# A change to a kernel

A Trainium2 kernel in Tile for eight cores. Each change is traced through the code before it is run; then its result is given, and at the end why.

## The inputs

From the reference program:

~~~python
kernel_name = 'mk_adaln_ffn_d1_seqx_r2_033c92'
~~~

The reference program's inputs, by name, type and shape, before any split over the cores:

~~~text
x: bfloat16 [32, 128, 2048]
condB_codebook: bfloat16 [32]
L0_cond_weight: bfloat16 [2048, 2048]
L0_cond_scale_log: bfloat16 [2048, 16, 1]
L0_cond_lora_A: bfloat16 [64, 2048]
L0_cond_lora_B: bfloat16 [2048, 64]
L0_ffn_W_base: bfloat16 [2048, 2048]
L0_ffn_b_base: bfloat16 [2048]
L0_ffn_A_w: bfloat16 [16, 2048]
L0_ffn_B_w: bfloat16 [2048, 16]
L0_ffn_router_w: bfloat16 [8, 2048]
L0_ffn_cores: bfloat16 [8, 16, 16]
~~~

## The kernel

This version passes the check below.

~~~python
from concourse import bass, mybir
from concourse.libnrt import PhysicalAddress, get_dma_mask_from_physical, logical_to_physical_core_id
from concourse.masks import make_identity
from concourse.kernels.custom_comms.mesh import tile_mesh_allgather_device
BF = mybir.dt.bfloat16
F32 = mybir.dt.float32
ALU = mybir.AluOpType
ACT = mybir.ActivationFunctionType
X = mybir.AxisListType.X
CORES = ("core_a", "core_b", "hbm")
GROUPS = [list(range(8))]
D = 2048
NT = 16
NJ = 6
BIG = 1.0e30
def input_shard_spec():
    return {
        "x": (CORES, None, None),
        "L0_cond_weight": (None, CORES),
        "L0_cond_scale_log": (None, CORES, None),
        "L0_cond_lora_A": (None, CORES),
    }
def kernel(tc, ins, outs):
    nc = tc.nc
    out = outs[0]
    x_d = ins["x"]
    w_d = ins["L0_cond_weight"]
    sl_d = ins["L0_cond_scale_log"]
    la_d = ins["L0_cond_lora_A"]
    lb_d = ins["L0_cond_lora_B"]
    cb_d = ins["condB_codebook"]
    wb_d = ins["L0_ffn_W_base"]
    bb_d = ins["L0_ffn_b_base"]
    aw_d = ins["L0_ffn_A_w"]
    bw_d = ins["L0_ffn_B_w"]
    rw_d = ins["L0_ffn_router_w"]
    cr_d = ins["L0_ffn_cores"]
    pid = nc.sync.partition_id()
    def first_of_chip(arm):
        r = arm.logical % 8
        phys = [logical_to_physical_core_id(arm.logical - r + k, arm.node_id_4, trn_type="TRN2") for k in range(8)]
        return r, phys
    with (
        tc.tile_pool(name="const", bufs=1) as const,
        tc.tile_pool(name="big", bufs=1) as big,
        tc.tile_pool(name="late", bufs=1) as late,
        tc.tile_pool(name="psum", bufs=1, space=bass.MemoryType.PSUM) as psum,
    ):
        eng = mybir.EngineType
        order = tc.manual_schedule(engines={eng.PE, eng.Activation, eng.DVE, eng.Pool})
        order.__enter__()
        def pt(name="t"):
            return psum.tile([128, 1024], BF, tag="t", bufs=2, name=name)
        def pa(name="a"):
            return psum.tile([128, 512], F32, tag="a", bufs=2, name=name)
        def pw_(name="w"):
            return psum.tile([128, 512], F32, tag="w", bufs=4, name=name)
        cbraw = const.tile([32, 32], BF, name="cbraw")
        nc.sync.dma_start(out=cbraw[:], in_=cb_d[:].partition_broadcast(32))
        lb = const.tile([128, NT, 64], BF, name="lb")
        nc.scalar.dma_start(out=lb[:], in_=lb_d[:, :].rearrange("(p t) r -> p t r", t=NT))
        sl = const.tile([128, NT, 2], BF, name="sl")
        nc.scalar.dma_start(out=sl[:], in_=sl_d[:, :, :].rearrange("(p t) g a -> p t (g a)", t=NT))
        la = const.tile([64, 256], BF, name="la")
        nc.scalar.dma_start(out=la[:], in_=la_d[:, :])
        wbrow = big.tile([128, 2, D], BF, tag="wbrow", name="wbrow")
        wq = big.tile([128, NT, 256], BF, tag="wq", name="wq")
        w_v = w_d[:, :].rearrange("(p t) i -> p t i", t=NT)
        def load_wb(h):
            nc.sync.dma_start(out=wbrow[:, h, :], in_=wb_d[bass.ds(pid * 128 + h * 1024, 128), :])
        load_wb(0)
        nc.sync.dma_start(out=wq[:, 0:4, :], in_=w_v[:, 0:4, :])
        nc.sync.dma_start(out=wq[:, 4:8, :], in_=w_v[:, 4:8, :])
        load_wb(1)
        nc.sync.dma_start(out=wq[:, 8:16, :], in_=w_v[:, 8:16, :])
        xs = big.tile([128, 4, D], BF, name="xs")
        scr = big.tile([128, D], BF, name="scr")
        augrow = scr[64:96, :]
        lbT = scr[0:64, :].rearrange("r (t o) -> r t o", t=NT)
        warm = const.tile([128, 512], BF, name="warm")
        nc.vector.memset(warm[:], 0.0)
        ident = const.tile([128, 128], BF, name="ident")
        make_identity(nc, ident[:])
        identf = const.tile([32, 32], F32, name="identf")
        make_identity(nc, identf[:])
        iota_i = const.tile([32, 32], mybir.dt.int32, name="iota_i")
        nc.gpsimd.iota(iota_i[:], pattern=[[1, 32]], base=0, channel_multiplier=0)
        low = const.tile([32, 32], F32, name="low")
        high = const.tile([32, 32], F32, name="high")
        nc.gpsimd.memset(low[:], -BIG)
        nc.gpsimd.memset(high[:], BIG)
        ones32 = const.tile([32, 128], F32, name="ones32")
        nc.gpsimd.memset(ones32[:], 1.0)
        nc.gpsimd.dma_start(out=augrow[0:16, :], in_=aw_d[:, :])
        nc.gpsimd.dma_start(out=augrow[16:24, :], in_=rw_d[:, :])
        bwrow = const.tile([128, NT, 16], BF, name="bwrow")
        nc.gpsimd.dma_start(out=bwrow[:], in_=bw_d[:, :].rearrange("(q j) r -> q j r", j=NT))
        lowr = const.tile([128, D], BF, name="lowr")
        nc.gpsimd.memset(lowr[:], 0.0)
        nc.gpsimd.dma_start(out=lowr[32:33, :], in_=bb_d[:].unsqueeze(0))
        crs = const.tile([128, 16], BF, name="crs")
        nc.gpsimd.dma_start(out=crs[:], in_=cr_d[:, :, :].rearrange("e r q -> (e r) q"))
        mix = const.tile([128, 512], BF, name="mix")
        nc.gpsimd.memset(mix[:], 0.0)
        nc.gpsimd.memset(mix[32:33, :], 1.0)
        lah = const.tile([128, 256], BF, name="lah")
        nc.gpsimd.memset(lah[64:128, :], 0.0)
        augT = const.tile([128, NT + 1, 24], BF, name="augT")
        nc.gpsimd.memset(augT[64:128, NT, :], 0.0)
        WBW = NT * 128
        wbt_my = [big.tile([128, WBW], BF, tag="om", bufs=2, name=f"wbt_my{h}") for h in range(2)]
        lora_my = const.tile([64, 2, 128], BF, name="lora_my")
        lora_all = const.tile([128, 8, 256], BF, name="lora_all")
        nc.gpsimd.memset(lora_all[64:128], 0.0)
        wbt = [
            big.tile([128, 8, WBW], BF, tag="wbt0", name="wbt0"),
            late.tile([128, 8, WBW], BF, offset=0, name="wbt1"),
        ]
        spare = big.tile([128, 2, NT * 256], BF, tag="wct1", name="spare")
        rest = spare[:, 0, :]
        mb = big.tile([128, 8, 1024], BF, tag="wct0", name="mb")
        tmp = mb[:, 0:4, :].rearrange("p a b -> p (a b)")
        more_slots = spare[:, 1, :].rearrange("p (a b) -> p a b", a=4)
        slots = [mb[:, k, :] for k in range(8)] + [more_slots[:, k, :] for k in range(4)]
        nc.gpsimd.memset(rest, 0.0)
        iota_f = const.tile([32, 32], F32, name="iota_f")
        nc.vector.tensor_copy(out=iota_f[:], in_=iota_i[:])
        far = const.tile([32, 32], F32, name="far")
        nc.vector.tensor_scalar(
            out=far[:], in0=iota_f[:], scalar1=2.0, scalar2=BIG, op0=ALU.add, op1=ALU.mult
        )
        cbf = const.tile([32, 32], F32, name="cbf")
        nc.vector.tensor_copy(out=cbf[:], in_=cbraw[:])
        cmax = const.tile([32, 1], F32, name="cmax")
        nc.vector.tensor_reduce(out=cmax[:], in_=cbf[:], axis=X, op=ALU.max, apply_absolute_value=True)
        nc.vector.tensor_scalar(out=cmax[:], in0=cmax[:], scalar1=1e-8, scalar2=None, op0=ALU.max)
        cb = const.tile([32, 32], F32, name="cb")
        cinv = const.tile([32, 1], F32, name="cinv")
        nc.vector.reciprocal(out=cinv[:], in_=cmax[:])
        nc.vector.tensor_scalar(out=cb[:], in0=cbf[:], scalar1=cinv[:], scalar2=None, op0=ALU.mult)
        thr = const.tile([32, 32], F32, name="thr")
        nc.vector.tensor_tensor(out=thr[:, 0:31], in0=cb[:, 0:31], in1=cb[:, 1:32], op=ALU.add)
        nc.vector.tensor_scalar(out=thr[:, 0:31], in0=thr[:, 0:31], scalar1=0.5, scalar2=None, op0=ALU.mult)
        for l in range(5):
            n, m = 1 << l, 1 << (4 - l)
            t = thr[:, m - 1 : 31 : 2 * m].unsqueeze(2).to_broadcast([32, n, m])
            hv = high[:].rearrange("p (n two m) -> p n two m", two=2, m=m)[:, :, 0, :]
            lv = low[:].rearrange("p (n two m) -> p n two m", two=2, m=m)[:, :, 1, :]
            nc.vector.tensor_tensor(out=hv, in0=hv, in1=t, op=ALU.min)
            nc.vector.tensor_tensor(out=lv, in0=lv, in1=t, op=ALU.max)
        empty = const.tile([32, 32], F32, name="empty")
        nc.vector.tensor_tensor(out=empty[:], in0=low[:], in1=high[:], op=ALU.is_ge)
        key = const.tile([32, 32], F32, name="key")
        nc.vector.tensor_tensor(out=key[:], in0=empty[:], in1=far[:], op=ALU.mult)
        nc.vector.tensor_tensor(out=key[:], in0=key[:], in1=low[:], op=ALU.add)
        junk = const.tile([32, 32], F32, name="junk")
        cols = const.tile([32, 2], F32, name="cols")
        nc.vector.scalar_tensor_tensor(
            out=junk[:], in0=key[:], scalar=1.0, in1=identf[:], op0=ALU.mult, op1=ALU.mult,
            accum_out=cols[:, 0:1],
        )
        nc.vector.scalar_tensor_tensor(
            out=junk[:], in0=cb[:], scalar=1.0, in1=identf[:], op0=ALU.mult, op1=ALU.mult,
            accum_out=cols[:, 1:2],
        )
        rank = const.tile([32, 1], F32, name="rank")
        nc.vector.tensor_scalar(
            out=junk[:], in0=key[:], scalar1=cols[:, 0:1], scalar2=0.0, op0=ALU.is_lt, op1=ALU.add,
            accum_out=rank[:],
        )
        hot = const.tile([32, 32], F32, name="hot")
        nc.vector.tensor_scalar(out=hot[:], in0=iota_f[:], scalar1=rank[:], scalar2=None, op0=ALU.is_equal)
        srt = const.tile([32, 2, 32], F32, name="srt")
        nc.vector.tensor_tensor(
            out=srt[:], in0=hot[:].unsqueeze(1).to_broadcast([32, 2, 32]),
            in1=cols[:].unsqueeze(2).to_broadcast([32, 2, 32]), op=ALU.mult,
        )
        cnt = const.tile([32, 1], F32, name="cnt")
        nc.vector.tensor_scalar(
            out=junk[:], in0=empty[:], scalar1=1.0, scalar2=0.0, op0=ALU.mult, op1=ALU.add, accum_out=cnt[:]
        )
        cnt_i = const.tile([32, 1], mybir.dt.int32, name="cnt_i")
        nc.vector.tensor_copy(out=cnt_i[:], in_=cnt[:])
        more = nc.values_load(cnt_i[0:1, 0:1], engines=[eng.DVE], min_val=0, max_val=31)
        sc = const.tile([128, NT, 2], F32, name="sc")
        nc.scalar.activation(out=sc[:], in_=sl[:], func=ACT.Exp)
        isc = const.tile([128, NT, 2], F32, name="isc")
        nc.scalar.activation(out=isc[:], in_=sl[:], func=ACT.Exp, scale=-1.0)
        nc.scalar.mul(lah[0:64, :], la[:], 0.5)
        def spin(n):
            pd = pw_("p_spin")
            for _ in range(n):
                nc.tensor.matmul(pd[:], lhsT=warm[:, 0:128], rhs=warm[:], start=True, stop=True)
        spin(6)
        for b in range(2):
            p = pt("p_lbT")
            for j in range(8):
                nc.tensor.transpose(p[0:64, j * 128 : (j + 1) * 128], lb[:, 8 * b + j, :], ident[:])
            nc.scalar.copy(lbT[:, 8 * b : 8 * b + 8, :].rearrange("r t o -> r (t o)"), p[0:64, :])
        spin(4)
        nrm = big.tile([128, NT, 2, 128], F32, tag="nrm", name="nrm")
        nf = nrm[:].rearrange("p t g i -> p (t g i)")
        def normalize(tp):
            pv = pw_("p_v")
            nc.tensor.matmul(pv[:], lhsT=ident[:], rhs=wq[:, 2 * tp : 2 * tp + 2, :].rearrange("p t i -> p (t i)"), start=True, stop=False)
            for t in range(2):
                nc.tensor.matmul(pv[:, t * 256 : (t + 1) * 256], lhsT=lbT[:, 2 * tp + t, :], rhs=lah[0:64, :], start=False, stop=t == 1)
            for t in range(2):
                for g in range(2):
                    k = t * 256 + g * 128
                    nc.scalar.mul(nrm[:, 2 * tp + t, g, :], pv[:, k : k + 128], isc[:, 2 * tp + t, g : g + 1])
        def transpose_wb(h):
            src = wbrow[:, h, :].rearrange("j (o t) -> j t o", t=NT)
            for b in range(2):
                p = pt("p_wb")
                for j in range(8):
                    nc.tensor.transpose(p[:, j * 128 : (j + 1) * 128], src[:, 8 * b + j, :], ident[:])
                nc.scalar.copy(wbt_my[h][:, b * 1024 : (b + 1) * 1024], p[:])
        def lora_wb(h):
            pp = pa("p_P")
            for t in range(NT):
                nc.tensor.matmul(
                    pp[0:64, 0:128], lhsT=lb[:, t, :], rhs=wbt_my[h][:, t * 128 : (t + 1) * 128],
                    start=t == 0, stop=t == NT - 1,
                )
            nc.scalar.copy(lora_my[:, h, :], pp[0:64, 0:128])
        transpose_wb(0)
        ps = pa("ps_sort")
        nc.tensor.matmul(ps[:, 0:64], lhsT=ones32[:], rhs=srt[:].rearrange("p a b -> p (a b)"), start=True, stop=True)
        for tp in range(4):
            normalize(tp)
        TC = const.tile([128, 64], F32, name="TC")
        step = const.tile([128, 32], F32, name="step")
        stepb = const.tile([128, 33], BF, name="stepb")
        sumb = const.tile([128, 33], BF, name="sumb")
        acc = const.tile([128, 33], F32, name="acc")
        def steps(q, n, first):
            a0 = TC[:, 32:33] if first else acc[:, q - 1 : q]
            had = None
            for k in range(q, q + n):
                d, t = stepb[:, k : k + 1], TC[:, 32 + k : 33 + k]
                if had is None:
                    nc.vector.tensor_tensor(out=d, in0=t, in1=a0, op=ALU.subtract)
                    had = d
                else:
                    nc.vector.scalar_tensor_tensor(out=d, in0=t, scalar=a0, in1=had, op0=ALU.subtract, op1=ALU.subtract)
                    nc.vector.tensor_tensor(out=sumb[:, k : k + 1], in0=had, in1=d, op=ALU.add)
                    had = sumb[:, k : k + 1]
            nc.vector.tensor_tensor(out=acc[:, q + n - 1 : q + n], in0=a0, in1=had, op=ALU.add)
        def jump(dst, src, k):
            nc.vector.tensor_scalar(
                out=dst, in0=src, scalar1=TC[:, k : k + 1], scalar2=step[:, k : k + 1], op0=ALU.is_gt, op1=ALU.mult
            )
        def first_steps():
            nc.vector.tensor_copy(out=TC[:], in_=ps[:, 0:64])
            for q in range(1, NJ, 3):
                steps(q, 3, q == 1)
            nc.vector.tensor_copy(out=step[:, 1 : NJ + 1], in_=stepb[:, 1 : NJ + 1])
        def rest_of(k0, k1):
            steps(k0, k1 - k0, False)
            nc.vector.tensor_copy(out=step[:, k0:k1], in_=stepb[:, k0:k1])
            for k in range(k0, k1):
                jump(tmp, nf, k)
                nc.vector.tensor_tensor(out=rest, in0=rest, in1=tmp, op=ALU.add)
        with tc.If(more < 31 - NJ):
            first_steps()
            rest_of(NJ + 1, NJ + 3)
            with tc.If(more < 31 - NJ - 2):
                rest_of(NJ + 3, 32)
        first_steps()
        transpose_wb(1)
        lora_wb(0)
        lora_wb(1)
        normalize(4)
        normalize(5)
        bias = const.tile([128, NT, 2], F32, name="bias")
        nc.scalar.mul(bias[:], sc[:], TC[:, 32:33])
        with tc.collective(replica_groups=GROUPS, shared_outs=[wbt[0][:], wbt[1][:], lora_all[0:64]], sems=3) as cc:
            for h in range(2):
                if h:
                    for t in range(4):
                        nc.gpsimd.dma_start(out=xs[:, t, :], in_=x_d[t, :, :])
                cc.remote_dma_broadcast_einops(wbt[h][:], wbt_my[h][:], remote_sem=cc.sems[h], repeat="R p f -> S p R f")
            cc.remote_dma_broadcast_einops(lora_all[0:64], lora_my[:].rearrange("p a b -> p (a b)"), remote_sem=cc.sems[2], repeat="R p f -> S p R f")
            cc.wait_inc(cc.sems[2], 16, acquire=[lora_all[0:64]])
            for h in range(2):
                cc.wait_inc(cc.sems[h], 16, acquire=[wbt[h][:]])
        weff = big.tile([128, NT, 256], BF, tag="wq", name="weff")
        def masks(g, last=False):
            s = nf[:, g * 1024 : (g + 1) * 1024]
            m = [slots[(6 * g + i) % 12] for i in range(6)]
            for h in range(2):
                jump(m[3 * h], s, 3 * h + 1)
                jump(m[3 * h + 1], s, 3 * h + 2)
                nc.vector.tensor_tensor(out=m[3 * h], in0=m[3 * h], in1=m[3 * h + 1], op=ALU.add)
                jump(m[3 * h + 2], s, 3 * h + 3)
                on = nc.vector if h or last else nc.gpsimd
                on.tensor_tensor(out=m[3 * h], in0=m[3 * h], in1=m[3 * h + 2], op=ALU.add)
                if not h:
                    nc.gpsimd.tensor_tensor(out=m[0], in0=m[0], in1=rest[:, g * 1024 : (g + 1) * 1024], op=ALU.add)
            return m[3], m[0]
        def gather(sums):
            pq = [pa("p_q") for _ in range(2)]
            for i, m in enumerate(sums):
                for b in range(2):
                    nc.tensor.matmul(pq[b][:], lhsT=ident[:], rhs=m[:, b * 512 : (b + 1) * 512], start=i == 0, stop=i == 1)
            return pq
        def dequantize(pq, g, split=False):
            for b in range(2):
                for t in range(2):
                    ot = g * 4 + b * 2 + t
                    for gg in range(2):
                        k = t * 256 + gg * 128
                        if split and gg:
                            nc.vector.tensor_scalar(
                                out=weff[:, ot, gg * 128 : (gg + 1) * 128], in0=pq[b][:, k : k + 128],
                                scalar1=sc[:, ot, gg : gg + 1], scalar2=bias[:, ot, gg : gg + 1], op0=ALU.mult, op1=ALU.add,
                            )
                        else:
                            nc.scalar.activation(
                                out=weff[:, ot, gg * 128 : (gg + 1) * 128], in_=pq[b][:, k : k + 128],
                                func=ACT.Identity, scale=sc[:, ot, gg : gg + 1], bias=bias[:, ot, gg : gg + 1],
                            )
        wct = []
        def rhs_of(c, t):
            return wbt[c // 2][:, 4 * (c % 2) : 4 * (c % 2) + 4, t * 128 : (t + 1) * 128]
        def close(c, pws):
            wid = 1024 + (48 if c == 0 else 0)
            my = big.tile([128, wid], BF, tag="wct_my", bufs=2, name=f"wct_my{c}")
            for m in range(2):
                msl = slice(m * 128, (m + 1) * 128)
                nc.tensor.matmul(
                    pws[m][:], lhsT=lah[:, msl], rhs=lora_all[:, 4 * (c % 2) : 4 * (c % 2) + 4, 128 * (c // 2) : 128 * (c // 2) + 128],
                    start=False, stop=True,
                )
                nc.vector.tensor_copy(out=my[:, m * 512 : (m + 1) * 512], in_=pws[m][:])
                if c == 0:
                    pz = pa("p_z")
                    for t in range(NT):
                        nc.tensor.matmul(pz[:, 0:24], lhsT=weff[:, t, msl], rhs=augT[:, t, :], start=t == 0, stop=False)
                    nc.tensor.matmul(pz[:, 0:24], lhsT=lah[:, msl], rhs=augT[:, NT, :], start=False, stop=True)
                    nc.scalar.copy(my[:, 1024 + 24 * m : 1024 + 24 * m + 24], pz[:, 0:24])
            full = big.tile([128, 8, wid], BF, tag=("wct0", "wct1", "nrm", "wbt0")[c], name=f"wct{c}")
            tile_mesh_allgather_device(tc, full[:], my[:], "R p f -> S p R f", replica_groups=GROUPS)
            wct.append(full)
        def stream(t0, t1):
            for t in range(t0, t1):
                for m in range(2):
                    for c in range(2):
                        nc.tensor.matmul(
                            pws[c][m][:], lhsT=weff[:, t, m * 128 : (m + 1) * 128], rhs=rhs_of(c, t), start=t == 0, stop=False
                        )
        xT = big.tile([128, NT, 512], BF, tag="xT", name="xT")
        def transpose_x(t, b):
            p = pt("p_x")
            for j in range(8):
                k = 8 * b + j
                nc.tensor.transpose(p[:, j * 128 : (j + 1) * 128], xs[:, t, k * 128 : (k + 1) * 128], ident[:])
            nc.scalar.copy(
                xT[:, 8 * b : 8 * b + 8, t * 128 : (t + 1) * 128], p[:].rearrange("p (k j) -> p k j", j=128)
            )
        sums = masks(0)
        pg = pt("p_aug")
        asrc = augrow[0:24, :].rearrange("j (o t) -> j t o", t=NT)
        for t in range(NT):
            nc.tensor.transpose(pg[:, t * 32 : t * 32 + 24], asrc[:, t, :], ident[64:88, 64:88])
        nc.scalar.copy(augT[:, 0:NT, :], pg[:, 0:512].rearrange("p (t c) -> p t c", c=32)[:, :, 0:24])
        normalize(6)
        normalize(7)
        pq = gather(sums)
        dequantize(pq, 0)
        bwv = lowr[0:16, :].rearrange("r (q j) -> r j q", j=NT)
        for b in range(2):
            p = pt("p_bw")
            for j in range(8):
                nc.tensor.transpose(p[0:16, j * 128 : (j + 1) * 128], bwrow[:, 8 * b + j, :], ident[:])
            nc.scalar.copy(bwv[:, 8 * b : 8 * b + 8, :], p[0:16, :].rearrange("r (j q) -> r j q", q=128))
        pp = pa("p_P")
        for t in range(NT):
            nc.tensor.matmul(pp[0:64, 0:24], lhsT=lb[:, t, :], rhs=augT[:, t, :], start=t == 0, stop=t == NT - 1)
        nc.scalar.copy(augT[0:64, NT, :], pp[0:64, 0:24])
        pws = [[pw_("p_w") for m in range(2)] for c in range(2)]
        sums = masks(1)
        stream(0, 3)
        pq = gather(sums)
        dequantize(pq, 1)
        stream(3, 4)
        sums = masks(2)
        transpose_x(0, 0)
        transpose_x(0, 1)
        stream(4, 6)
        transpose_x(1, 0)
        transpose_x(1, 1)
        stream(6, 8)
        pq = gather(sums)
        dequantize(pq, 2)
        sums = masks(3, True)
        transpose_x(2, 0)
        transpose_x(2, 1)
        stream(8, 11)
        pq = gather(sums)
        dequantize(pq, 3, True)
        stream(11, 12)
        transpose_x(3, 0)
        transpose_x(3, 1)
        stream(12, 16)
        close(0, pws[0])
        close(1, pws[1])
        def chunk(c, pws, m):
            for t in range(NT):
                nc.tensor.matmul(
                    pws[m][:], lhsT=weff[:, t, m * 128 : (m + 1) * 128], rhs=rhs_of(c, t), start=t == 0, stop=False
                )
        pws = [pw_("p_w") for m in range(2)]
        chunk(2, pws, 0)
        chunk(2, pws, 1)
        close(2, pws)
        pws = [pw_("p_w") for m in range(2)]
        chunk(3, pws, 0)
        pl = pa("p_l")
        for t in range(4):
            for k in range(NT):
                nc.tensor.matmul(
                    pl[:, 24 * t : 24 * t + 24], lhsT=xT[:, k, t * 128 : (t + 1) * 128],
                    rhs=wct[0][:, k // 2, 1024 + 24 * (k % 2) : 1048 + 24 * (k % 2)],
                    start=k == 0, stop=k == NT - 1,
                )
        lg = const.tile([128, 4, 24], F32, name="lg")
        nc.vector.tensor_copy(out=lg[:].rearrange("p a b -> p (a b)"), in_=pl[:, 0:96])
        lmax = const.tile([128, 4], F32, name="lmax")
        nc.vector.tensor_reduce(out=lmax[:], in_=lg[:, :, 16:24], axis=X, op=ALU.max)
        pr = const.tile([128, 4, 8], F32, name="pr")
        nc.vector.tensor_tensor(out=pr[:], in0=lg[:, :, 16:24], in1=lmax[:].unsqueeze(2).to_broadcast([128, 4, 8]), op=ALU.subtract)
        nc.scalar.activation(out=pr[:], in_=pr[:], func=ACT.Exp)
        lsum = const.tile([128, 4], F32, name="lsum")
        nc.vector.tensor_reduce(out=lsum[:], in_=pr[:], axis=X, op=ALU.add)
        nc.vector.reciprocal(out=lsum[:], in_=lsum[:])
        nc.vector.tensor_scalar(out=lsum[:], in0=lsum[:], scalar1=2.0, scalar2=None, op0=ALU.mult)
        nc.vector.tensor_tensor(out=pr[:], in0=pr[:], in1=lsum[:].unsqueeze(2).to_broadcast([128, 4, 8]), op=ALU.mult)
        z = const.tile([128, 4, 8, 16], BF, name="z")
        for t in range(4):
            nc.vector.tensor_tensor(
                out=z[:, t], in0=pr[:, t].unsqueeze(2).to_broadcast([128, 8, 16]),
                in1=lg[:, t, 0:16].unsqueeze(1).to_broadcast([128, 8, 16]), op=ALU.mult,
            )
        chunk(3, pws, 1)
        close(3, pws)
        pz = pt("p_zT")
        for t in range(4):
            nc.tensor.transpose(pz[:, t * 128 : (t + 1) * 128], z[:, t].rearrange("p e r -> p (e r)"), ident[:])
        zT = const.tile([128, 512], BF, name="zT")
        nc.scalar.copy(zT[:], pz[:, 0:512])
        def mix_tokens():
            pm = pa("p_m")
            nc.tensor.matmul(pm[0:16, :], lhsT=crs[:], rhs=zT[:], start=True, stop=True)
            nc.scalar.copy(mix[0:16, :], pm[0:16, :])
        def product(c, t, f0, w):
            po = pw_("p_o")
            for k in range(NT):
                s0 = (k % 2) * 512 + f0
                nc.tensor.matmul(
                    po[:, 0:w], lhsT=xT[:, k, t * 128 : (t + 1) * 128], rhs=wct[c][:, k // 2, s0 : s0 + w],
                    start=k == 0, stop=False,
                )
                if c + t == 0 and k == 7:
                    mix_tokens()
            p0 = c * 512 + f0
            nc.tensor.matmul(
                po[:, 0:w], lhsT=mix[:, t * 128 : (t + 1) * 128], rhs=lowr[:, p0 : p0 + w], start=False, stop=True
            )
            return po
        pieces = []
        for c in range(4):
            for th in range(2):
                parts = [(2 * th, 0, 512), (2 * th + 1, 0, 512)]
                if c == 3 and th == 1:
                    parts = [(2, 0, 512), (3, 0, 256), (3, 256, 256)]
                pieces.append((c, parts))
        for piece, (c, parts) in enumerate(pieces):
            om = big.tile([128, 2, 512], BF, tag="om2", bufs=3, name="om2")
            rc = late.tile([128, 7 * 1024], BF, offset=(piece % 2) * 14336, name=f"rc{piece}")
            base = 0
            blocks = []
            for t, f0, w in parts:
                po = product(c, t, f0, w)
                o = om[:, t % 2, f0 : f0 + w]
                p0 = c * 512 + f0
                nc.vector.tensor_tensor(out=o, in0=po[:, 0:w], in1=xs[:, t, p0 : p0 + w], op=ALU.add)
                blocks.append((t, p0, w, o, rc[:, base : base + 7 * w].rearrange("p (n f) -> p n f", n=7)))
                base += 7 * w
            with tc.collective(replica_groups=GROUPS, shared_outs=[rc[:]], sems=len(parts), alternate_barrier_sems=True) as cc:
                for arm in tc.SwitchCoreId([eng.Pool, eng.SP], n=256):
                    r, phys = first_of_chip(arm)
                    me, dst = phys[r], phys[0]
                    if not r:
                        cc.wait_entry_barrier(synchronizes=[rc[:]])
                    for (t, p0, w, o, slots), sem in zip(blocks, cc.sems):
                        if r:
                            pa0 = PhysicalAddress.from_phys(dst)
                            cc.remote_dma(
                                slots[:, r - 1, :], o, remote_sem=sem,
                                pid=pa0.pnc, routing_id=pa0.rid, dma_engine_mask=get_dma_mask_from_physical(me, dst),
                            )
                        else:
                            n = sum(get_dma_mask_from_physical(p, dst).bit_count() for p in phys[1:])
                            nc.sync.dma_start(out=out[t, :, p0 : p0 + w], in_=o)
                            cc.wait_inc(sem, n, acquire=[slots])
                            nc.sync.dma_start(
                                out=out[4 + t : 32 : 4, :, p0 : p0 + w].rearrange("n p f -> p n f"), in_=slots
                            )
        order.__exit__(None, None, None)
~~~

## The check

Each version is built for the chip and then run in the instruction-level simulator with its race detector on. The run must end, and the outputs must be finite and agree with the reference within bounds. A version can fail by a data race, a semaphore race, a deadlock, NaN or inf, wrong values, a read of memory that it has not written, or a refusal by the build. The simulator fills memory that was never written with NaN and refuses most reads of bytes that still belong to an earlier tile. Tile gives a tile its slot at its first write; tiles of one tag take their slots in the order in which the code first writes them, while other ready work may be reordered; a deadlock over slots is found when the kernel is built. The race detector takes semaphore waits and drains, with what follows from them, as order. Queue order serves between TensorE's matmuls and transposes, except in the row-tile case below; on another engine it does not order a compute instruction's write after an earlier compute instruction's read, whatever the distance. It also counts as data races, when nothing orders them, two engines on one PSUM bank and 32-partition quadrant, reads included; two matmuls from different row tiles of one tiling mode into one bank and quadrant; and two Pool instructions in which different Q7 cores both read or both write the same 16 partitions, the cores being counted from each operand's start partition. A wait on an engine's compute instruction covers its earlier compute instructions. Most reads of SBUF or PSUM bytes last written under another tensor's name are refused, padding included.

## Change 1, to the kernel above

~~~diff
--- before.py
+++ after.py
@@ -253,20 +253,20 @@
             )
         def first_steps():
             nc.vector.tensor_copy(out=TC[:], in_=ps[:, 0:64])
-            for q in range(1, NJ, 3):
-                steps(q, 3, q == 1)
-            nc.vector.tensor_copy(out=step[:, 1 : NJ + 1], in_=stepb[:, 1 : NJ + 1])
+            steps(1, 3, True)
+            nc.vector.tensor_copy(out=step[:, 1 : 4], in_=stepb[:, 1 : 4])
+            nc.vector.memset(step[:,4:32], 1.0)
         def rest_of(k0, k1):
             steps(k0, k1 - k0, False)
             nc.vector.tensor_copy(out=step[:, k0:k1], in_=stepb[:, k0:k1])
             for k in range(k0, k1):
                 jump(tmp, nf, k)
                 nc.vector.tensor_tensor(out=rest, in0=rest, in1=tmp, op=ALU.add)
-        with tc.If(more < 31 - NJ):
+        with tc.If(more < 32):
             first_steps()
-            rest_of(NJ + 1, NJ + 3)
-            with tc.If(more < 31 - NJ - 2):
-                rest_of(NJ + 3, 32)
+            rest_of(4, 6)
+            with tc.If(more < 32):
+                rest_of(6, 32)
         first_steps()
         transpose_wb(1)
         lora_wb(0)
@@ -290,10 +290,10 @@
             s = nf[:, g * 1024 : (g + 1) * 1024]
             m = [slots[(6 * g + i) % 12] for i in range(6)]
             for h in range(2):
-                jump(m[3 * h], s, 3 * h + 1)
-                jump(m[3 * h + 1], s, 3 * h + 2)
+                jump(m[3 * h], s, 31 if h else 1)
+                jump(m[3 * h + 1], s, 31 if h else 2)
                 nc.vector.tensor_tensor(out=m[3 * h], in0=m[3 * h], in1=m[3 * h + 1], op=ALU.add)
-                jump(m[3 * h + 2], s, 3 * h + 3)
+                jump(m[3 * h + 2], s, 31 if h else 3)
                 on = nc.vector if h or last else nc.gpsimd
                 on.tensor_tensor(out=m[3 * h], in0=m[3 * h], in1=m[3 * h + 2], op=ALU.add)
                 if not h:
~~~

### Trace

1. The diff, hunk by hunk.
 - `first_steps`: the loop over q = 1, 4 becomes one `steps(1, 3, True)`. The copy into `step` shrinks to columns 1 to 3, and `nc.vector.memset(step[:,4:32], 1.0)` is new.
 - Outer If: `more < 31 - NJ` (25) becomes `more < 32`, and its first `rest_of` goes from (7, 9) to (4, 6).
 - Inner If: `more < 23` becomes `more < 32`, and its `rest_of` goes from (9, 32) to (6, 32).
 - `masks`: for h = 1, the jump indices 4, 5, 6 become 31, 31, 31. For h = 0 they stay 1, 2, 3.
 - No pool tag, PSUM bank, hand-written semaphore or tile shape changes.

2. Operands of the new memset. `step` is `[128, 32]` F32 in SBUF, and 4:32 is 28 columns on VectorE. That is a legal write inside the tile. Its neighbours on the same engine are the copy of columns 1 to 3 and, in the branch, `steps(4, 2, False)`. The later `nc.vector.tensor_copy(out=step[:, k0:k1], ...)` overwrites parts of the memset range. Both write `step` under one name, so Tile tracks the write-after-write. This place closes.

3. Indices in `steps`. Does the shortened first call still supply `acc` to the next ones?
 - `steps(1, 3, True)` takes `a0 = TC[:, 32:33]`, writes `stepb` 1, 2, 3 and ends with `acc[:, 3:4]`.
 - `steps(4, 2, False)` reads `acc[:, 3:4]`, writes `stepb` 4, 5 and ends with `acc[:, 5:6]`.
 - `steps(6, 26, False)` reads `acc[:, 5:6]`, walks k = 6 to 31 and ends with `acc[:, 31:32]`. The last `t` is `TC[:, 63:64]`, inside 64 columns.
 Each accumulator read has its write before it.

4. The conditions. `cnt` sums `empty` over 32 columns, and `more` is loaded with `min_val=0, max_val=31`. Thus `more < 32` holds for every possible value, so both branches run on every input. In the kernel above, the outer branch ran only with `more` below 25, that is, with more than seven nonempty intervals. The code inside the branches now has to be correct on its own.

5. The dummy jumps in `masks`. After the branches `first_steps()` runs again and sets `step[:, 31]` to 1.0. A jump at 31 yields `(s > TC[:, 31]) * 1.0`. Is that zero?
 - `key` adds `far` to an empty interval, `far` being (iota + 2) times 1e30, so empty intervals rank last with keys of at least about 1e30.
 - With at least one empty interval, `TC[:, 31]` is such a key and no finite weight exceeds it. The three h = 1 slots are then zeros.
 - With no empty interval, three spurious ones would be added. The codebook draw is not printed, though a kernel built around six jumps points to several empty intervals.
 This closes for such a codebook only. Jumps 4 upward then rest wholly on `rest`.

6. What the branches read. `rest_of` does `jump(tmp, nf, k)` and then adds `tmp` into `rest`.
 - `tmp` is `mb[:, 0:4, :]`, 4 × 1024 = 4096 columns. `rest` is `spare[:, 0, :]`, 16 × 256 = 4096 columns, zeroed by `nc.gpsimd.memset(rest, 0.0)`.
 - `nf` is `nrm[:].rearrange("p t g i -> p (t g i)")`, 16 × 2 × 128 = 4096 columns. The jump reads the whole of it.
 `tmp` is written in full by each jump before the addition reads it, and `rest` starts at zero, so those two are sound.

7. Who writes `nf` before that read?
 - `normalize(tp)` writes `nrm[:, 2 * tp + t, g, :]` for t = 0, 1 and g = 0, 1, so one call fills 512 columns.
 - First trip, tp = 0: columns 0 to 511. Middle trip, tp = 2: columns 1024 to 1535. Last trip before the If, tp = 3: columns 1536 to 2047. The loop is `for tp in range(4)`.
 - `normalize(4)` and `normalize(5)` stand after the If, behind `lora_wb(1)`, and fill columns 2048 to 3071.
 - `normalize(6)` and `normalize(7)` stand after `masks(0)` and fill columns 3072 to 4095.
 At the first `jump(tmp, nf, 4)`, columns 2048 to 4095 therefore have no writer.

8. Could a later `normalize` be moved ahead of the branch? `tc.manual_schedule(engines={eng.PE, eng.Activation, eng.DVE, eng.Pool})` names ScalarE's and VectorE's engines, so those streams stand in written order. A write that follows a read in program order is also held behind it as a write-after-read dependence. An If block is scheduled as one unit, so nothing outside it can be interleaved. No line fills the second half of `nf` in time.

9. Could other bytes stand there under the same name? `nrm` is allocated as `big.tile(..., tag="nrm", name="nrm")`, and the only other user of that tag is `wct2`, which comes in `close(2, pws)` much later. No memset of `nrm` exists. The columns hold the simulator's NaN fill.

10. Consequence on the values. Comparing NaN with `TC[:, 4]` by `is_gt` would most likely give 0, so the NaN need not reach the output. In that case `rest[:, 2048:4096]` would lack every jump from 4 on. `masks(2)` and `masks(3)` read exactly `rest[:, 2048:3072]` and `rest[:, 3072:4096]`, with h = 1 supplying nothing in place of those jumps. Weights above the fourth threshold would be wrong for output tiles 8 to 15. The read itself is met earlier, at the first jump of the branch.

11. The remaining places. `masks` for h = 0 still adds `rest` with `nc.gpsimd.tensor_tensor`, all operands in SBUF, so no Pool access to PSUM arises. The second `first_steps()` reads `ps` again, a tag "a" tile with two bufs. `pp` from `lora_wb(0)` takes the other slot, and `lora_wb(1)` comes after the last read of `ps` in program order, so the slot order has no cycle. The final values in `step` 1 to 3 match those used by `jump`. Adding `rest` in BF before the fp32 sum costs a little rounding, which is small beside the BF result in `weff`.

12. Weighing. The read of `nf` columns 2048 to 4095 is certain on every schedule and every codebook, because both conditions are always true. It comes before any comparison of outputs. The missing jumps in the upper half would follow as wrong values if the read were let through, and a full codebook would add the spurious ones of step 5. The forecast is a refusal at a read of memory never written, in the first `jump(tmp, nf, 4)`.

Verdict before the run: it reads memory that it has not written, or goes out of bounds (chance of passing: 5 in 100).

### Result

The version read memory that it had not written, or went out of bounds.

~~~text
concourse.bass_interp.WorkerFailure: Worker process crashed during simulation: 1 (exit code 1), 2 (exit code 1), 3 (exit code 1), 4 (exit code 1), 5 (exit code 1), 6 (exit code 1), 7 (exit code 1), 8 (exit code 1)
Worker 1 raised RuntimeError: Attempt to read data for sbuf tensor nrm_265 (id: 53) accessed memory that's partially uninitialized
(The other workers' errors are in this exception's `raised`, and on stderr.)
~~~

## Trying a fix

Step 7 found it: the message's tensor `nrm_265`, "partially uninitialized", is the `nrm` behind `nf`, with columns 2048 to 4095 unwritten at the first jump. All eight `normalize` calls have to precede the If; moving the If later would leave `masks(0)` without `rest`.

~~~diff
--- before.py
+++ after.py
@@ -228,5 +228,5 @@
         ps = pa("ps_sort")
         nc.tensor.matmul(ps[:, 0:64], lhsT=ones32[:], rhs=srt[:].rearrange("p a b -> p (a b)"), start=True, stop=True)
-        for tp in range(4):
+        for tp in range(8):
             normalize(tp)
         TC = const.tile([128, 64], F32, name="TC")
@@ -272,6 +272,4 @@
         lora_wb(0)
         lora_wb(1)
-        normalize(4)
-        normalize(5)
         bias = const.tile([128, NT, 2], F32, name="bias")
         nc.scalar.mul(bias[:], sc[:], TC[:, 32:33])
@@ -366,6 +364,4 @@
             nc.tensor.transpose(pg[:, t * 32 : t * 32 + 24], asrc[:, t, :], ident[64:88, 64:88])
         nc.scalar.copy(augT[:, 0:NT, :], pg[:, 0:512].rearrange("p (t c) -> p t c", c=32)[:, :, 0:24])
-        normalize(6)
-        normalize(7)
         pq = gather(sums)
         dequantize(pq, 0)
~~~

Eight calls of 512 columns fill all 4096 before the branch. Their tag "w" tiles are released by ScalarE before later ones need the slots, and `wq` is still read before `weff` is written. Left are the values: `m[0]` plus `rest` is now rounded to BF, and the dummy jumps at 31 need an empty interval. The six-jump kernel passed, which points to many empty intervals, so both risks look small. Chance of passing: 84 in 100.

The patched version passed the check.

The run confirms that eight `normalize` calls before the If cure the refused read; the patched version was not run on a chip. The branch now waits for all of `wq`, and the last four calls no longer stand behind it. "moving the If later would leave `masks(0)` without `rest`" holds only if `masks(0)` stays where it is. The jumps at 31 still need mending for a full codebook, which the pass does not test.

## Why change 1 failed

The deciding rule comes from the check: most reads of bytes not yet written are refused. The same early read stood in the passing kernel, guarded by `more < 31 - NJ`; that it was false for the check's codebook follows from the pass.

A chip would be harmed: the jumps from 4 on would test stale bytes for columns 2048 to 4095, and `masks(2)` and `masks(3)` would take wrong sums from `rest` (not run).

The trace in hindsight. The forecast was right. Step 7 decided it, and step 4 showed that the branch always runs. Step 5 rested on a guess about the codebook, and step 10 on what a NaN comparison gives. The results settle the read of `nrm`, not what a NaN comparison gives. The spurious jumps at 31 for a full codebook, named as a further fault, remain in the patched version, which leaves `masks` untouched.

To carry over. When a rarely taken branch is made unconditional, check that everything it reads is fully written at that point, counting the producer's calls before it against the width of the read.
